# A change to a kernel

A Trainium2 kernel in raw Bass. Each change is traced through the code before it is run; then its result is given, and at the end why.

## The inputs

From the reference program:

~~~python
kernel_name = 'mk_decoder_postln_d2_seqx_r8_8e0897'
~~~

The reference program's inputs, by name, type and shape:

~~~text
x: float32 [4, 256, 256]
ctx_512: float32 [4, 512, 64]
L0_attn_Wq: float32 [256, 256]
L0_attn_Wk: float32 [256, 256]
L0_attn_Wv: float32 [256, 256]
L0_attn_Wo: float32 [256, 256]
L0_xattn_Wq: float32 [2048, 256]
L0_xattn_w_kc_q: float32 [16, 128, 192]
L0_xattn_w_kc_kv: float32 [16, 128, 64]
L0_xattn_W_qr: float32 [16, 192, 64]
L0_xattn_W_kr: float32 [16, 64, 64]
L0_xattn_Wo: float32 [256, 2048]
L0_ffn_gate_w: float32 [8, 256]
L0_ffn_w13: float32 [8, 512, 256]
L0_ffn_w2: float32 [8, 256, 256]
L0_ffn_sw1: float32 [256, 256]
L0_ffn_sw2: float32 [256, 256]
L0_ffn_sw3: float32 [256, 256]
L0_ffn_expert_bias: float32 [8]
L1_attn_w_qkv: float32 [768, 256]
L1_attn_q_norm_w: float32 [256]
L1_attn_k_norm_w: float32 [256]
L1_attn_w_o: float32 [256, 256]
L1_xattn_Wq: float32 [2048, 256]
L1_xattn_w_kc_q: float32 [16, 128, 192]
L1_xattn_w_kc_kv: float32 [16, 128, 64]
L1_xattn_W_qr: float32 [16, 192, 64]
L1_xattn_W_kr: float32 [16, 64, 64]
L1_xattn_Wo: float32 [256, 2048]
L1_ffn_gate_w: float32 [32, 256]
L1_ffn_Wg: float32 [32, 256, 96]
L1_ffn_Wu: float32 [32, 256, 96]
L1_ffn_Wd: float32 [32, 96, 256]
L1_ffn_cWg: float32 [16, 256, 128]
L1_ffn_cWu: float32 [16, 256, 128]
L1_ffn_cWd: float32 [16, 128, 256]
~~~

## The kernel

This version passes the check below. Parts that the changes do not touch are left out, as marked.

~~~python
from contextlib import ExitStack
import numpy as np
import concourse.bass as bass
from concourse import mybir
F32 = mybir.dt.float32
F32R = mybir.dt.float32r
BF16 = mybir.dt.bfloat16
I32 = mybir.dt.int32
U32 = mybir.dt.uint32
ALU = mybir.AluOpType
ACT = mybir.ActivationFunctionType
AX = mybir.AxisListType
P = 128
B, S, D = 4, 256, 256
NT = B * S // P
DC = D // P
L, DK = 512, 64
KC = L // P
H, K, DQ = 16, 128, 192
NPAIR = H // 2
UNITS = B * NPAIR * 2 * 2
# ... lines 22 to 35 left out
def program(nc, a, out):
    ctx = ExitStack()
    with ctx:
# ... lines 39 to 47 left out
        ps = [ctx.enter_context(nc.psum_tensor(f"ps{i}", [P, 512], F32)) for i in range(8)]
        def sem(name):
            return ctx.enter_context(nc.semaphore(name))
        def at(kb, n, dt=F32, pattern=None, **k):
            words = n if dt != BF16 else n // 2
            v = mem[:, int(kb * 256):int(kb * 256) + words]
            v = v if dt == F32 else v.bitcast(dt)
            return v.rearrange(pattern, **k) if pattern else v
# ... lines 56 to 58 left out
        ident = at(204, P)
        identb = at(204.5, P, BF16)
        small = at(17, 7 * 256)
        KV = at(24, B * KC * 2 * DK, pattern="p (n c d) -> p n c d", c=2, d=DK)
        KH, KL = ([rat(kb + 2 * b, L) for b in range(B)] for kb in (32, 192))
        QS = [rat(40 + 2 * h, B * S // 2) for h in range(H)]
        PW = at(72, NPAIR * D, pattern="p (g n) -> p g n", g=NPAIR)
        PR = [at(kb, L) for kb in (80, 82, 84, 86, 200, 202)]
        SB = [0, 1, 2, 7]
        CT = [at(kb, NPAIR * B * S, pattern="p (g s) -> p g s", g=NPAIR) for kb in (144, 136)]
        PT = [at(88 + 8 * i, 4 * 2 * S, pattern="p (k h s) -> p k h s", k=KC, h=2) for i in range(2)]
        AR = 104
# ... lines 71 to 77 left out
        ld = {}
        def load(eng, name, dst, src):
            ld[name] = sem("ld_" + name) if name not in ld else ld[name]
            eng.dma_start(dst, src).then_inc(ld[name], 16)
        def declare(*names):
            for n in names:
                ld[n] = sem("ld_" + n)
        declare("x", "xT", "a0qk", "a0v", "a0o", "kv", "ident", "x0fold", "x0proj")
# ... lines 86 to 90 left out
        def link(eng, s, key, ins):
            steps[key] += 1
            ins.then_inc(s, 1)
            eng.wait_ge(s, steps[key])
        a0_qk, a0_qk_ev, a0_v, a0_v_ev = sem("a0_qk"), sem("a0_qk_ev"), sem("a0_v"), sem("a0_v_ev")
# ... lines 96 to 102 stand in the diff
        x_pv, x_ctx = sem("context_psum"), sem("context_ready")
        s_out = sem("out_stored")
        raw_ld = [sem(f"raw_loaded{i}") for i in range(3)]
        q_a, q_c, q_d = sem("q_exponents"), sem("q_rounded"), sem("q_clipped")
        declare("sw", "route", "a1w", "a1tab", "a1n", "x1proj", "x1fold", "x1q", "x1tab")
# ... lines 108 to 139 left out
        A0 = [at(80 + 2 * i, DC * D, pattern="p (m f) -> p m f", m=DC) for i in range(2)]
        AT0 = [at(84 + 2 * i, DC * D, pattern="p (c e) -> p c e", c=DC) for i in range(2)]
        a0nm, a0sum, a0rec = (col(2 * B).rearrange("p (b m) -> p b m", m=2) for _ in range(3))
        SC0 = float(1.0 / np.sqrt(8))
        F0 = AR + 8
# ... lines 145 to 162 stand in the diff
        rnd_w = (at(136, 512), [at(138, 512, BF16), at(139, 512, BF16)])
        rnd_a = (at(80, 512), [at(82, 512, BF16), at(83, 512, BF16)])
        wq8 = at(112, NW8 * 512, BF16, "p (k n) -> p k n", k=NW8)
        w13T = at(136, DC * E0 * 2 * HID, BF16, "p (c n) -> p c n", c=DC)
        w2T = at(152, 2 * E0 * D, BF16, "p (c n) -> p c n", c=2)
# ... lines 168 to 208 left out
        wq_1 = at(136, H * D, pattern="p (h d) -> p h d", h=H)
        kcq_1 = at(152, H * DQ, pattern="p (h q) -> p h q", h=H)
        kckv_1 = at(164, H * DK, pattern="p (h d) -> p h d", h=H)
        wo_1 = at(168, H * D, pattern="p (h n) -> p h n", h=H)
        wqr_1 = at(184, H * DQ, pattern="p (h q) -> p h q", h=H)
        wkr_1 = at(196, H * DK, pattern="p (h d) -> p h d", h=H)
        W2 = at(104, 2 * NPAIR * 3 * DK, pattern="p (v g c d) -> p v g c d", v=2, g=NPAIR, c=3)
        AQ = at(168, DC * H * DQ, pattern="p (c n) -> p c n", c=DC)
        qtab = at(128, 2 * 3 * S, pattern="p (v c s) -> p v c s", v=2, c=3)
        QR = [at(80 + 12 * i, 3 * 2 * 512, pattern="p (c v s) -> p c v s", c=3, v=2) for i in range(2)]
        slots = nc.dram_tensor("slots", ((DUMMY + 1) * P, ROW), F32).ap()
        sums = [nc.dram_tensor(f"sums{i}", (B * S + P, D), F32).ap() for i in range(2)]
# ... lines 221 to 240 left out
        posf = at(59.5, NT * K1, pattern="p (t j) -> p t j", j=K1)
        pos = at(59.75, NT * K1).bitcast(I32).rearrange("p (t j) -> p t j", j=K1)
        counts, tiles_of, start_of, end_of, shift_of = (at(61 + 0.125 * i, 1) for i in range(5))
        from_start, from_end, inside = (at(62 + 0.25 * i, 64) for i in range(3))
        table = at(63, 4 * 64, pattern="p (k i) -> p k i", k=4)
# ... lines 246 to 251 stand in the diff
                return v.rearrange("(k p) d -> p k d", p=P)
            load(sp, "xT", XT, a["xT"])
            load(sp, "a0qk", wqk, a["a0_wqk"])
            load(sp, "a0v", wv0, a["a0_wv"])
            load(sp, "x", XW, a["x"])
            load(sp, "ident", ident, a["ident"])
# ... lines 258 to 264 stand in the diff
                load(sp, "x0proj", dst, a[name])
            load(sp, "route", gate0, a["f0_gate"])
            load(sp, "route", gate1, a["f1_gate"])
            load(sp, "route", iota, a["iota"])
            load(sp, "route", bias0, a["f0_bias"])
# ... lines 270 to 276 stand in the diff
                if k == 0:
                    sp.wait_ge(ld["route"], 80)
                    sp.dma_start(blocks_of(sums[0])[:, NT:NT + 1, :], empty_row[:, 0:D].unsqueeze(1)).then_inc(s_fill, 16)
                    sp.dma_start(blocks_of(sums[1]), empty_row[:, 0:D].unsqueeze(1).to_broadcast([P, NT + 1, D])).then_inc(s_fill, 16)
                b0, b1 = 11 * k, min(11 * k + 11, DUMMY + 1)
# ... lines 282 to 336 left out
        def _(pe):
            def keep_clock(count, bank, moving):
                for _ in range(count):
                    pe.matmul(bank, identb, moving, start=True, stop=True)
            def output_and_layernorm(n, product, router=None):
                last = n == SUBLAYERS - 1
                def transposes(t):
# ... lines 344 to 347 left out
                    for c in range(DC):
                        mm = pe.transpose(ps[4 + t % 2][:, c * P:(c + 1) * P], X[:, t, c * P:(c + 1) * P], ident)
                    mm.then_inc(xTp_ready, 1)
                def logits(t):
                    dst, gate, done, per = router
                    pe.wait_ge(xT_ready, NT * n + t + 1)
                    if t == 0:
                        pe.wait_ge(ld["route"], 80)
# ... lines 356 to 359 left out
                        mm.then_inc(done, 1)
                for t in range(NT):
                    g = NT * n + t
                    if g >= 2:
                        pe.wait_ge(y_added, g - 1)
# ... lines 365 to 370 stand in the diff
                    for t in range(NT - 2, NT + 1):
                        if t < NT:
                            transposes(t)
                        if router:
                            logits(t - 1)
            def channel_attention():
                pe.wait_ge(ld["xT"], 16)
                pe.wait_ge(ld["a0qk"], 16)
# ... lines 379 to 385 left out
                pe.wait_ge(ld["a0v"], 16)
# ... lines 387 to 403 left out
                def probs_transposed(b):
# ... lines 405 to 407 left out
                    for c in range(DC):
                        for m in range(DC):
                            mm = pe.transpose(ps[6 + b % 2][:, c * D + m * P:c * D + (m + 1) * P],
                                              A0[b % 2][:, m, c * P:(c + 1) * P], ident)
# ... lines 412 to 425 left out
                pe.wait_ge(ld["ident"], 16)
# ... lines 427 to 431 left out
            def channel_attention_out(t, bank):
                if t == 0:
                    pe.wait_ge(ld["a0o"], 16)
                pe.wait_ge(a0_o_ev, t // 2 + 1)
                for m in range(DC):
                    mm = pe.matmul(bank, oT0[:, m, t * P:(t + 1) * P], wo0[:, m, :], start=m == 0, stop=m == DC - 1)
                return mm
            def context_transposed(lay):
                pe.wait_ge(kv_rot, 2)
                for b in range(B):
                    if b >= 2:
                        pe.wait_ge(kvt_ev, B * lay + b - 1)
                    for k in range(KC):
# ... lines 445 to 484 stand in the diff
                    for p in range(2):
                        for hh in range(2):
                            h = 2 * (2 * g + p) + hh
                            mm = pe.matmul(dst[64 * hh:64 * hh + 64, p * D:(p + 1) * D], kckv[:, h, :], wo[:, h, :],
                                           start=True, stop=True)
                    mm.then_inc(fold_mm, 1)
# ... lines 491 to 497 stand in the diff
                        pe.wait_ge(x_qlo, k - 3)
                    elif half == 1:
                        pe.wait_ge(x_exp, UNITS // 2 - 3 + p)
                    for c in range(DC):
                        mm = pe.matmul(ps[SB[k % 4]][:, :], NW[:, c, p * P:(p + 1) * P],
                                       XT[:, c, half * 512:(half + 1) * 512], start=c == 0, stop=c == DC - 1)
                    mm.then_inc(x_q, 1)
            def turned_probs_wait(lay, j, eng=pe):
                if lay == 0:
                    eng.wait_ge(x_tev_a, j + 1)
                elif j % 2:
# ... lines 509 to 511 left out
            def cross_attention(lay, first, end):
                u0, g0 = UNITS * lay, UNITS // 4 * lay
                for i in range(first, end + 8):
                    if i < end:
                        if i % (UNITS // 2) == 0:
# ... lines 517 to 519 left out
                            pe.wait_ge(kvt_ev, B * lay + B)
                        g, qt, hh = i // 4, i // 2 % 2, i % 2
                        b, p = g // NPAIR, g % NPAIR
                        if i >= 4:
                            pe.wait_ge(x_exp, u0 + i - 3)
                        q = QS[2 * p + hh][:, (b % 2) * S + qt * P:(b % 2) * S + (qt + 1) * P]
# ... lines 526 to 528 left out
                    if first <= j < end:
# ... lines 530 to 532 left out
                        for k in range(KC):
                            mm = pe.transpose(ps[3 + j % 2][:, k * P:(k + 1) * P], PR[j % 6][:, k * P:(k + 1) * P], ident)
                        mm.then_inc(x_t, 1)
                    g, k = i // 4 - 2, i % 4
                    if first <= 4 * g:
                        b = g // NPAIR
# ... lines 539 to 543 left out
                        for hh in range(2):
                            mm = pe.matmul(ps[5 + g % 2][64 * hh:64 * hh + 64, 0:S], KV[:, b * KC + k, 0, :],
                                           PT[g % 2][:, k, hh, :], start=k == 0, stop=k == KC - 1)
                        if k == KC - 1:
                            mm.then_inc(x_pv, 1)
            def cross_attention_out(lay):
                def product(t, bank):
                    pe.wait_ge(x_ctx, UNITS // 4 * lay + (NPAIR if t < 2 else UNITS // 4))
                    for p in range(NPAIR):
                        mm = pe.matmul(bank, CT[lay][:, p, t * P:(t + 1) * P], PW[:, p, :], start=p == 0, stop=p == NPAIR - 1)
                    return mm
                return product
            def experts_layer0():
# ... lines 557 to 590 left out
                pe.wait_ge(ld["sw"], 48)
# ... lines 592 to 634 left out
            def experts_layer0_out(t, bank):
# ... lines 636 to 638 left out
                for c in range(2):
                    pe.matmul(bank, shT[:, c, t * P:(t + 1) * P], sw2T[:, c, :], start=c == 0, stop=False)
                for j in range(2):
                    for e in range(E0):
                        for c in range(2):
                            mm = pe.matmul(bank, HM[2 * (t // 4) + j][:, e, c, (t % 4) * P:(t % 4 + 1) * P],
                                           w2T[:, c, e * D:(e + 1) * D], start=False, stop=j == c == 1 and e == E0 - 1)
                return mm
            def window_attention():
                pe.wait_ge(ld["a1w"], 48)
                def transposes(t):
# ... lines 650 to 654 left out
                    for k, src in enumerate((SQ, SK)):
                        for c in range(8):
                            mm = pe.transpose(ps[4 + 2 * k + c // 4][:, (c % 4) * P:(c % 4 + 1) * P],
                                              src[t % 2][:, c * P:(c + 1) * P].bitcast(F32), ident)
# ... lines 659 to 676 left out
                for n in range(U1 + 6):
# ... lines 678 to 682 left out
                    if n < U1:
# ... lines 684 to 689 left out
                        rows = slice(64 * (i % 2), 64 * (i % 2) + 64)
# ... lines 691 to 703 left out
                    if 0 <= j < U1:
# ... lines 705 to 707 left out
                        for c in range(4):
                            mm = pe.transpose(ps[3 + j % 2][:, c * P:(c + 1) * P], pr1[j % 5][:, c * P:(c + 1) * P], ident)
# ... lines 710 to 726 left out
            def window_attention_out(t, bank):
                pe.wait_ge(a1_ao, 12 * (t // 2) + (12 if t % 2 else 4))
                for c in range(4):
                    mm = pe.matmul(bank, aT1[:, c, t * P:(t + 1) * P], wo1[c // 2][:, c % 2, :], start=c == 0, stop=c == 3)
                return mm
# ... lines 732 to 738 stand in the diff
                pe.wait_ge(a1_ao, U1)
                fold_outputs(bank, kckv_1, wo_1)
                pe.wait_ge(ld["x1fold"], 32)
                for g in range(NPAIR // 2):
                    for v in range(2):
                        dst, r = bank(), slice(64 * v, 64 * v + 64)
                        for p in range(2):
                            h = 2 * (2 * g + p)
                            o = 3 * DK * p
                            for c, hd, q0 in ((0, h, 0), (2, h + 1, 64)):
                                pe.matmul(dst[:, o + c * DK:o + (c + 1) * DK], wqr_1[r, hd, q0:q0 + P],
                                          wkr_1[r, hd, :], start=True, stop=True)
                            for vv in range(2):
                                rr, q0 = slice(64 * vv, 64 * vv + 64), 0 if v else P
                                mm = pe.matmul(dst[rr, o + DK:o + 2 * DK], wqr_1[rr, h + v, q0:q0 + 64],
                                               wkr_1[rr, h + v, :], start=True, stop=True)
                        mm.then_inc(fold_mm, 1)
                pe.wait_ge(ld["x1q"], 32)
                for h in range(H):
                    dst = bank()
                    for c in range(DC):
                        mm = pe.matmul(dst[:, c * DQ:(c + 1) * DQ], wq_1[:, h, c * P:(c + 1) * P], kcq_1[:, h, :],
                                       start=True, stop=True)
                    mm.then_inc(fold_mm, 1)
            def queries_layer1(half):
                def narrow(k):
                    p = k % NPAIR
# ... lines 766 to 768 left out
                    if k == NPAIR:
# ... lines 770 to 773 left out
                    dst, src = ps[4 + k % 2], QR[k % 2]
                    for v in range(2):
                        for hh, c in ((0, 0), (1, 2)):
                            pe.matmul(dst[64 * hh:64 * hh + 64, :], W2[:, v, p, c, :], src[:, c, v, :], start=v == 0, stop=False)
                    for hh in range(2):
                        mm = pe.matmul(dst[64 * hh:64 * hh + 64, :], W2[:, hh, p, 1, :], src[:, 1, hh, :], start=False, stop=True)
# ... lines 780 to 786 stand in the diff
                        q = 3 * k + ch
                        if q == 3:
                            pe.wait_ge(kvt_ev, 2 * B)
                        if q >= 4:
                            pe.wait_ge(x_rope, q - 3)
# ... lines 792 to 799 left out
                narrow((half + 1) * NPAIR - 1)
# ... lines 801 to 816 left out
            def experts_layer1():
                pe.wait_ge(e_tabs, 1)
                at_large, at_small = {}, {}
                def rows_turned(i):
# ... lines 821 to 823 left out
                    for c in range(DC):
                        mm = pe.transpose(ps[i % 2][:, c * P:(c + 1) * P], rows1[:, i % 8, c * P:(c + 1) * P], ident)
                    mm.then_inc(e_xt, 1)
                def gates(i):
# ... lines 828 to 832 left out
                    elif chunk < MIDDLE:
# ... lines 834 to 847 left out
                def acts_turned(i):
# ... lines 849 to 851 left out
                    pe.transpose(ps[4 + i % 2][0:I1, 0:P], ab1[:, i % 2, 0:I1], ident)
                    pe.transpose(ps[4 + i % 2][:, P:2 * P], ab1[:, i % 2, I1:I1 + IC1], ident).then_inc(e_t, 1)
# ... lines 854 to 861 left out
                for n in range(TILES + 2):
                    if n + 1 < TILES:
                        rows_turned(n + 1)
                    if n < TILES:
                        gates(n)
                    if 1 <= n <= TILES:
                        acts_turned(n - 1)
                    if n >= 2:
# ... lines 870 to 876 stand in the diff
            experts_layer0()
            output_and_layernorm(2, experts_layer0_out)
# ... lines 879 to 885 stand in the diff
                cross_attention(1, half * UNITS // 2, (half + 1) * UNITS // 2)
            output_and_layernorm(4, cross_attention_out(1), (lambda t: ps[RB[t // 2]][:, t % 2 * E1:(t % 2 + 1) * E1], gate1, e_log, 2))
            dispatch_layer1()
            experts_layer1()
        @block.vector
# ... lines 891 to 896 stand in the diff
                    dve.wait_ge(rstd_ready, g + 1)
                    dve.tensor_scalar(X[:, t, :], X[:, t, :], aggr[:, t, 0:1], rstd[:, t:t + 1],
                                      ALU.subtract, ALU.mult).then_inc(xn_ready, 1)
                for t in range(NT):
                    g = NT * n + t
                    if g == 0:
                        dve.wait_ge(ld["x"], 16)
                    dve.wait_ge(o_ready, g + 1)
                    dve.tensor_tensor(X[:, t, :], ps[2 + t % 2][:, 0:D], X[:, t, :], ALU.add).then_inc(y_added, 1)
                    dve.wait_ge(y_added, g + 1)
                    step(dve.bn_stats(stats, X[:, t, :]))
                    dve.bn_aggr(aggr[:, t, :], stats).then_inc(var_ready, 1)
# ... lines 909 to 914 stand in the diff
                    dve.wait_ge(a0_v, k + 1)
                    dve.tensor_copy(vT[:, k // 2, (k % 2) * 512:(k % 2 + 1) * 512], ps[2 + k % 2][:, :]).then_inc(a0_v_ev, 1)
                def neg_max(b):
                    dve.wait_ge(a0_s, b + 1)
                    sc = ps[4 + b % 2][:, :].rearrange("p (m f) -> p m f", m=DC)
# ... lines 920 to 933 left out
            def context_transposed(lay):
                for b in range(B):
# ... lines 936 to 939 left out
                    dve.tensor_tensor(KL[b], ps[6 + b % 2][:, :], KH[b].bitcast(F32), ALU.subtract).then_inc(kvt_ev, 1)
            def low_queries(k, bank):
                dve.wait_ge(x_qhi, k + 1)
                for hh in range(2):
                    r, o = slice(64 * hh, 64 * hh + 64), slice(64 - 64 * hh, 128 - 64 * hh)
# ... lines 945 to 968 stand in the diff
                    if lay == 0 and i % (UNITS // 2) == 0 and i < end:
                        for k in range(8 * (2 * i // UNITS), 8 * (2 * i // UNITS) + 8):
                            low_queries(k, SB[k % 4])
                    if i < end:
                        dve.wait_ge(x_s, u0 + i + 1)
# ... lines 974 to 995 left out
            def exponents(k, src, part=None):
                pw, st, hi, lo = blkP[k % 2], blkS[k % 2], blkC[k % 2], blkN[k % 2]
                ex = expo[k % 2]
                if part in (None, 0):
# ... lines 1000 to 1003 left out
                    step(dve.tensor_scalar(ex.bitcast(I32), src.bitcast(I32), 0x7F800000, None, ALU.bitwise_and))
                if part in (None, 1):
                    step(dve.tensor_reduce(pw, by_block(src), AX.X, ALU.max, apply_absolute_value=True))
# ... lines 1007 to 1021 left out
            def experts_layer0():
                dve.wait_ge(ld["route"], 80)
# ... lines 1024 to 1121 left out
            def window_attention():
                dve.wait_ge(ld["a1n"], 16)
                dve.wait_ge(ld["a1tab"], 32)
# ... lines 1125 to 1135 left out
                for t in range(NT + 2):
                    if t < NT:
# ... lines 1138 to 1147 left out
                        src = qh[t % 2].rearrange("p (h d) -> p h d", d=HD1)
                        rot = rb.rearrange("p (h d) -> p h d", d=HD1)
                        for lo, hi in ((0, hf), (hf, 0)):
                            last = dve.tensor_tensor(rot[:, :, lo:lo + hf], src[:, :, hi:hi + hf],
# ... lines 1152 to 1193 left out
            def fold_layer1():
                f = FOLDS0
                def copy(f, dst, src):
                    dve.wait_ge(fold_mm, f + 1)
                    dve.tensor_copy(dst, src).then_inc(fold_ev, 1)
                for g in range(NPAIR // 2):
                    copy(f, PW[:, 2 * g:2 * g + 2, :], ps[6 + f % 2][:, :].rearrange("p (a b) -> p a b", a=2))
                    f += 1
                for g in range(NPAIR // 2):
                    for v in range(2):
                        copy(f, W2[:, v, 2 * g:2 * g + 2, :, :].rearrange("p g c d -> p (g c d)"), ps[6 + f % 2][:, 0:6 * DK])
                        f += 1
                for h in range(H):
                    copy(f, AQ[:, :, h * DQ:(h + 1) * DQ], ps[6 + f % 2][:, 0:2 * DQ].rearrange("p (c q) -> p c q", c=DC))
                    f += 1
            def rotated_queries(half):
                dve.wait_ge(ld["x1tab"], 16)
                if half == 1:
                    dve.wait_ge(x_pv, UNITS // 4 + UNITS // 8)
                for k in range(half * NPAIR, (half + 1) * NPAIR):
                    if k >= 2:
                        dve.wait_ge(x_q2, k - 1)
                    for ch in range(3):
                        q = 3 * k + ch
                        dve.wait_ge(x_q1, q + 1)
                        bank = ps[SB[q % 4]]
                        for v in range(2):
                            if ch != 1:
                                last = dve.tensor_tensor(QR[k % 2][:, ch, v, :].rearrange("p (b s) -> p b s", b=2),
                                                         bank[:, :].rearrange("p (b s) -> p b s", b=2),
                                                         qtab[:, v, ch, :].unsqueeze(1).to_broadcast([P, 2, S]), ALU.mult)
                                continue
                            for hh in range(2):
                                r = slice(64 * hh, 64 * hh + 64)
                                last = dve.tensor_tensor(QR[k % 2][64 * v:64 * v + 64, 1, hh, :].rearrange("p (b s) -> p b s", b=2),
                                                         bank[r, :].rearrange("p (b s) -> p b s", b=2),
                                                         qtab[r, v, 1, :].unsqueeze(1).to_broadcast([64, 2, S]), ALU.mult)
                        last.then_inc(x_rope, 1)
                    if k % NPAIR:
                        low_queries(16 + k - 1, 4 + (k - 1) % 2)
                low_queries(16 + k, 4 + k % 2)
            def route_layer1(b):
                two = slice(2 * b, 2 * b + 2)
# ... lines 1237 to 1267 left out
            def tables_layer1():
                r = slice(0, E1)
# ... lines 1270 to 1288 left out
            def experts_layer1():
# ... lines 1290 to 1333 left out
                    step(dve.bn_stats(stats, X[:, t, :]))
                    dve.bn_aggr(aggr[:, t, :], stats).then_inc(var_ready, 1)
                    dve.wait_ge(var_ready, g + 1)
                    if t >= 1:
                        normalise(t - 1)
# ... lines 1339 to 1345 stand in the diff
            experts_layer0()
            output_and_layernorm(2)
            window_attention()
            output_and_layernorm(3)
            fold_layer1()
# ... lines 1351 to 1353 left out
                cross_attention(1, half * UNITS // 2, (half + 1) * UNITS // 2)
            output_and_layernorm(4)
            for b in range(B):
                route_layer1(b)
            tables_layer1()
# ... lines 1359 to 1368 stand in the diff
                                   ps[4 + t % 2][:, 0:D].rearrange("p (c s) -> p c s", c=DC), ACT.Copy)\
                       .then_inc(xT_ready, 1)
            def channel_attention():
                for t in range(NT):
                    act.wait_ge(a0_qk, t + 1)
                    act.activation(qk[:, t, :], ps[t % 2][:, :], ACT.Copy).then_inc(a0_qk_ev, 1)
# ... lines 1375 to 1384 left out
                for b in range(B):
# ... lines 1386 to 1388 left out
                    act.activation(oT0[:, :, b * S:(b + 1) * S],
                                   ps[b % 2][:, :].rearrange("p (m s) -> p m s", m=DC), ACT.Copy).then_inc(a0_o_ev, 1)
            def high_queries(k, bank):
                for hh in range(2):
                    r = slice(64 * hh, 64 * hh + 64)
                    last = act.activation(QS[2 * (k % NPAIR) + hh][r, :], ps[bank][r, :], ACT.Copy)
                last.then_inc(x_qhi, 1)
            def cross_attention(lay, first, end):
                u0, g0 = UNITS * lay, UNITS // 4 * lay
                for i in range(first, end + 9):
# ... lines 1399 to 1411 left out
                    if first <= j < end and (lay == 0 or j % 2 == 0):
# ... lines 1413 to 1416 left out
                        act.activation(PT[g % 2][:, :, j % 2, (j // 2 % 2) * P:(j // 2 % 2 + 1) * P],
                                       ps[3 + j % 2][:, :].rearrange("p (k s) -> p k s", k=KC), ACT.Copy)\
                           .then_inc(x_tev_a, 1)
                    g = i // 4 - 3
                    if i % 4 == 0 and first <= 4 * g:
                        b, p = g // NPAIR, g % NPAIR
                        act.wait_ge(x_pv, g0 + g + 1)
                        act.activation(CT[lay][:, p, b * S:(b + 1) * S], ps[5 + g % 2][:, 0:S], ACT.Copy).then_inc(x_ctx, 1)
            def experts_layer0():
                act.wait_ge(f_log, 1)
                act.activation(score0.rearrange("p t e -> p (t e)"), ps[0][:, 0:NT * E0], ACT.Sigmoid).then_inc(f_sig, 1)
                for f in range(NW8 // 2):
                    act.wait_ge(f_wt, f + 1)
                    dst = w13T[:, :, f * 512:(f + 1) * 512] if f < 8 else w2T[:, :, (f - 8) * 512:(f - 7) * 512]
                    act.activation(dst, ps[4 + f % 2][:, :].bitcast(BF16).rearrange("p (c n) -> p c n", c=DC), ACT.Copy)\
                       .then_inc(f_wt_ev, 1)
                for f in range(4 * E0):
                    act.wait_ge(f_mr, f + 1)
                    act.activation(mrow[:, f // 2, (f % 2) * 512:(f % 2 + 1) * 512], ps[4 + f % 2][:, :], ACT.Copy)\
                       .then_inc(f_mr_ev, 1)
                def turned(s, done, bank, ev):
                    act.wait_ge(done, s + 1)
                    act.activation(qT8[:, s, :, :], ps[bank + s % 2][:, :].bitcast(BF16).rearrange("p (c t) -> p c t", c=DC),
                                   ACT.Copy).then_inc(ev, 1)
# ... lines 1441 to 1465 left out
            def window_attention():
                def high_parts(t):
# ... lines 1468 to 1472 left out
                    for dst, o in ((q[:, :, :, 0, :], 0), (k[:, :, 0, :, :], D)):
                        src = qk1[t % 2][:, o:o + D].rearrange("p (h d) -> p h d", d=HD1).unsqueeze(2)
                        last = act.activation(dst, src.to_broadcast([P, NH1, 2, HD1]), ACT.Copy)
                    last.then_inc(a1_gh, 1)
                for t in range(NT + 2):
                    if t < NT:
# ... lines 1479 to 1483 left out
                        act.activation(V1[t][:, :, 0, :], ps[2 * (t % 2) + 1][:, 0:D].rearrange("p (h d) -> p h d", d=HD1), ACT.Copy)\
# ... lines 1485 to 1489 left out
                    if j >= 0:
                        act.wait_ge(a1_tp, j + 1)
                        for bank, dst, c in ((4, qS, 0), (5, qS, 4), (6, kS, 0)):
                            last = act.activation(dst[j // 2][:, c:c + 4, (j % 2) * P:(j % 2 + 1) * P],
                                                  ps[bank][:, :].rearrange("p (c s) -> p c s", c=4), ACT.Copy)
                        last.then_inc(a1_tev, 1)
                for n in range(U1 + 4):
# ... lines 1497 to 1510 left out
                    if 0 <= j < U1:
# ... lines 1512 to 1514 left out
                        act.activation(PTh[j % 3], ps[3 + j % 2][:, :], ACT.Copy).then_inc(a1_th, 1)
            def narrow_queries(half):
                for k in range(half * NPAIR, (half + 1) * NPAIR):
                    act.wait_ge(x_q2, k + 1)
                    high_queries(16 + k, 4 + k % 2)
            def experts_layer1():
                for b in range(B):
                    two = slice(2 * b, 2 * b + 2)
# ... lines 1523 to 1527 left out
                def rows_turned(i):
# ... lines 1529 to 1531 left out
                    act.activation(xT1[:, i % 2, :, :], ps[i % 2][:, 0:D].rearrange("p (c s) -> p c s", c=DC), ACT.Copy).then_inc(e_xte, 1)
                rows_turned(0)
                for n in range(TILES):
                    if n + 1 < TILES:
                        rows_turned(n + 1)
                    act.wait_ge(e_gu, n + 1)
                    if n >= 2:
# ... lines 1539 to 1544 stand in the diff
            experts_layer0()
            output_and_layernorm(2)
            window_attention()
            output_and_layernorm(3)
            for half in range(2):
# ... lines 1550 to 1554 left out
        def _(pool):
# ... lines 1556 to 1564 left out
            def rotate_context():
                pool.wait_ge(ld["kv"], 32)
# ... lines 1567 to 1570 left out
                hf = DK // 2
                pool.tensor_tensor(by_batch(KV[:, :, 0, :], 0, DK), by_batch(kvraw, 0, DK), table(0, 0, DK), ALU.mult)
                pool.tensor_tensor(by_batch(kvtmp, 0, hf), by_batch(kvraw, hf, DK), table(1, 0, hf), ALU.mult)
                step(pool.tensor_tensor(by_batch(kvtmp, hf, DK), by_batch(kvraw, 0, hf), table(1, hf, DK), ALU.mult))
# ... lines 1575 to 1586 left out
            def rounded(k, src, rnd, part=None):
# ... lines 1588 to 1591 left out
                if part in (None, 1):
                    step(pool.tensor_tensor(rnd[0], ex, src, ALU.add))
# ... lines 1594 to 1602 left out
            def window_attention():
                pool.wait_ge(o_ready, 3 * NT)
                pool.wait_ge(ld["a1tab"], 32)
# ... lines 1606 to 1649 left out
            pool.wait_ge(ld["ident"], 16)
            pool.tensor_copy(identb, ident).then_inc(s_identb, 1)
# ... lines 1652 to 1663 left out
def layouts(i):
    f = np.float32
    def rows(w, n=P):
        w = np.asarray(w)
        return np.ascontiguousarray(w.reshape(w.shape[0] // n, n, w.shape[1]).transpose(1, 0, 2))
    def T(w):
        return np.asarray(w).T
# ... lines 1671 to 1678 left out
    x = np.asarray(i["x"]).reshape(B * S, D)
# ... lines 1680 to 1684 left out
    o["a0_wqk"] = rows(np.concatenate([np.asarray(i["L0_attn_Wq"]), np.asarray(i["L0_attn_Wk"])], 1))
    o["a0_wv"] = rows(i["L0_attn_Wv"])
    o["a0_wo"] = rows(i["L0_attn_Wo"])
    o["ident"] = np.eye(P, dtype=f)
    o["kv"] = rows(np.asarray(i["ctx_512"]).reshape(B * L, DK))
    s, c = rope(L, DK, True)
    sg = np.concatenate([-s[:, :DK // 2], s[:, DK // 2:]], 1)
    o["kvtab"] = np.ascontiguousarray(np.stack([c, sg], 0).reshape(2, KC, P, DK).transpose(2, 0, 1, 3))
    def heads(w):
        return np.ascontiguousarray(np.asarray(w).transpose(1, 0, 2))
# ... lines 1695 to 1702 stand in the diff
        return np.ascontiguousarray(np.broadcast_to(np.asarray(v), (P,) + np.asarray(v).shape))
    o["f0_gate"], o["f1_gate"] = rows(T(i["L0_ffn_gate_w"])), rows(T(i["L1_ffn_gate_w"]))
    o["iota"] = over(np.arange(E1, dtype=f))
    o["f0_bias"] = over(i["L0_ffn_expert_bias"])
    o["f0_sw1"], o["f0_sw3"], o["f0_sw2"] = (rows(T(i[f"L0_ffn_sw{k}"])) for k in (1, 3, 2))
    w = np.concatenate([np.asarray(i["L0_ffn_w13"]).reshape(-1, D), np.asarray(i["L0_ffn_w2"]).reshape(-1, D)])
    o["f0_w"] = np.ascontiguousarray(w.reshape(-1, 2, P, D).transpose(2, 0, 1, 3)).reshape(P, -1, 2 * D)
    o["a1_wqkv"] = rows(T(i["L1_attn_w_qkv"]))
    w = T(i["L1_attn_w_o"]).reshape(4, 4, 1, HD1, D)
    o["a1_wo"] = np.ascontiguousarray(np.broadcast_to(w, (4, 4, 2, HD1, D)).reshape(4, P, D).transpose(1, 0, 2))
    o["a1_norm"] = over(np.stack([np.asarray(i["L1_attn_q_norm_w"]), np.asarray(i["L1_attn_k_norm_w"])]))
    s, c = rope(S, HD1, False)
    o["a1_rope"] = np.ascontiguousarray(np.stack([np.concatenate([c, c], 1), np.concatenate([-s, s], 1)])
# ... lines 1716 to 1718 left out
    o["a1_mask"] = np.ascontiguousarray(np.concatenate([m[:P, :P], m[P:, :]], 1))
    o["x1_wq"] = heads(np.asarray(i["L1_xattn_Wq"]).reshape(H, K, D))
    o["x1_kcq"] = heads(i["L1_xattn_w_kc_q"])
    wqr = np.asarray(i["L1_xattn_W_qr"]).transpose(2, 0, 1)
    o["x1_wqr"] = np.ascontiguousarray(np.concatenate([wqr, np.roll(wqr, -DQ // 2, axis=2)]))
    wkr = np.asarray(i["L1_xattn_W_kr"]).transpose(2, 0, 1)
    o["x1_wkr"] = np.ascontiguousarray(np.concatenate([wkr, wkr]))
    o["x1_kckv"] = heads(i["L1_xattn_w_kc_kv"])
    o["x1_wo"] = heads(T(i["L1_xattn_Wo"]).reshape(H, K, D))
    s, c = rope(S, DQ, True)
    s, hf = s.T, DQ // 2
    turned = np.concatenate([s[hf:], -s[:hf]])
    o["x1_tab"] = np.ascontiguousarray(np.stack([np.tile(c.T, (2, 1)), np.tile(turned, (2, 1))])
                                       .reshape(2, 3, P, S).transpose(2, 0, 1, 3))
    def chunks(g, u, d):
        g, u, d = (np.asarray(v) for v in (g, u, d))
        e, _, n = g.shape
# ... lines 1736 to 1738 left out
        return np.concatenate([up, down], 2)
    large = chunks(i["L1_ffn_Wg"], i["L1_ffn_Wu"], i["L1_ffn_Wd"])
    small = chunks(i["L1_ffn_cWg"], i["L1_ffn_cWu"], i["L1_ffn_cWd"])
    o["f1_w"] = np.ascontiguousarray(np.concatenate([large[0::2], large[1::2], small], 2))
# ... lines 1743 to 1745 left out
    cst[:, 272:336] = np.ascontiguousarray(np.where(k[:, None] < k[None, :], 0x3F80, 0).astype(np.uint16)).view(f)
# ... lines 1747 to 1757 left out
def kernel(**inputs):
# ... lines 1759 to 1762 left out
    for name, v in layouts(inputs).items():
        arrays[f"in_{name}_dram"] = v
        args[name] = nc.dram_tensor(f"in_{name}_dram", v.shape, mybir.dt.from_np(v.dtype), kind="ExternalInput").ap()
# ... lines 1766 to 1769 left out
    return np.ascontiguousarray(got.transpose(1, 0, 2)).reshape(B, S, D)
~~~

## The check

Each version is built for the chip and then run in the instruction-level simulator with its race detector on. The run must end, and the outputs must be finite and agree with the reference within bounds. A version can fail by a data race, a semaphore race, a deadlock, NaN or inf, wrong values, a read of memory that it has not written, or a refusal by the build. The simulator fills memory that was never written with NaN and refuses most reads of bytes that still belong to an earlier tile.

## Change 1, to the kernel above

~~~diff
--- before.py
+++ after.py
@@ -96,7 +96,7 @@
         a0_s, a0_max, a0_exp, a0_nrm = sem("a0_scores"), sem("a0_max"), sem("a0_exp"), sem("a0_normed")
         a0_t, a0_t_ev, a0_av, a0_o_ev = sem("a0_probsT"), sem("a0_probsT_ev"), sem("a0_av"), sem("a0_out_ev")
         kv_rot, kvt_mm, kvt_hi, kvt_ev = sem("kv_rotated"), sem("kvT_psum"), sem("kvT_high"), sem("kvT_ready")
-        fold_mm, fold_ev = sem("fold_psum"), sem("fold_ready")
+        fold_mm, fold_ev, fold_ev_a = sem("fold_psum"), sem("fold_ready"), sem("fold_ready_odd")
         x_q, x_qhi, x_qlo, x_rope = sem("q_psum"), sem("q_high"), sem("q_low"), sem("q_rotated")
         x_s, x_max, x_exp, x_nrm = sem("scores"), sem("neg_max"), sem("probs"), sem("probs_normed")
         x_rec, x_t, x_tev_a, x_tev_d = sem("sum_recip"), sem("probsT_psum"), sem("probsT_even"), sem("probsT_odd")
@@ -145,18 +145,20 @@
         wq_0 = at(F0, H * D, pattern="p (h d) -> p h d", h=H)
         kcqa_0 = at(F0 + 16, H * K, pattern="p (h k) -> p h k", h=H)
         kcqb_0 = at(F0 + 24, H * K, pattern="p (h k) -> p h k", h=H)
-        wqr_0 = at(F0 + 32, H * DQ, pattern="p (h q) -> p h q", h=H)
-        wkr_0 = at(F0 + 44, H * DK, pattern="p (h d) -> p h d", h=H)
+        wqr_0 = at(F0 + 32, NPAIR * DQ, pattern="p (g q) -> p g q", g=NPAIR)
+        wkr_0 = at(F0 + 44, NPAIR * DK, pattern="p (g d) -> p g d", g=NPAIR)
         kckv_0 = at(F0 + 48, H * DK, pattern="p (h d) -> p h d", h=H)
         wo_0 = at(F0 + 52, H * D, pattern="p (h n) -> p h n", h=H)
         NW = at(F0 + 68, DC * H * DK, pattern="p (c n) -> p c n", c=DC)
         T1a = at(88, H * DK, pattern="p (h d) -> p h d", h=H)
         T1b = at(92, H * DK, pattern="p (h d) -> p h d", h=H)
         T2 = at(96, H * DK, pattern="p (h d) -> p h d", h=H)
+        T2T = at(80, NPAIR * K, pattern="p (g k) -> p g k", g=NPAIR)
+        NWT = at(40, NPAIR * D, pattern="p (g n) -> p g n", g=NPAIR)
         kvraw = at(AR + 88, B * KC * DK, pattern="p (n d) -> p n d", d=DK)
         kvtmp = at(AR + 92, B * KC * DK, pattern="p (n d) -> p n d", d=DK)
         kvtab = at(100, 2 * KC * DK, pattern="p (a k d) -> p a k d", a=2, k=KC)
-        FOLDS0, FOLDS1 = 14, 28
+        FOLDS0, FOLDS1 = 20, 28
         NW8 = 24
         rawq = [at(104, 512), at(106, 512), at(140, 512)]
         expo = [at(108, 512), at(110, 512)]
@@ -246,6 +248,22 @@
         R = [at(kb, NT * D, pattern="p (t d) -> p t d", t=NT) for kb in (48, 56)]
         RB = [6, 7, 0, 1]
         block = ctx.enter_context(nc.Block())
+        def folded(k, copy):
+            src = ps[6 + k % 2]
+            if k < 2:
+                return copy(T1a[:, 8 * k:8 * k + 8, :], src[:, :].rearrange("p (h d) -> p h d", d=DK))
+            if k < 4:
+                return copy(T1b[0:64, 8 * (k - 2):8 * (k - 2) + 8, :], src[0:64, :].rearrange("p (h d) -> p h d", d=DK))
+            if k < 6:
+                return copy(T2T[:, 4 * (k - 4):4 * (k - 4) + 4, :], src[:, :].rearrange("p (g k) -> p g k", k=K))
+            if k < 8:
+                return copy(T2[:, 8 * (k - 6):8 * (k - 6) + 8, :], src[:, :].rearrange("p (h d) -> p h d", d=DK))
+            if k < 12:
+                return copy(NWT[:, 2 * (k - 8):2 * (k - 8) + 2, :], src[:, :].rearrange("p (g n) -> p g n", g=2))
+            if k < 16:
+                return copy(NW[:, :, (k - 12) * D:(k - 11) * D].rearrange("p c (g n) -> p g c n", g=2),
+                            src[:, :].rearrange("p (g c n) -> p g c n", g=2, c=DC))
+            return copy(PW[:, 2 * (k - 16):2 * (k - 16) + 2, :], src[:, :].rearrange("p (g n) -> p g n", g=2))
         @block.sync
         def _(sp):
             def blocks_of(v):
@@ -258,7 +276,7 @@
             load(sp, "kv", kvraw, a["kv"])
             load(sp, "kv", kvtab, a["kvtab"])
             load(sp, "a0o", wo0, a["a0_wo"])
-            for dst, name in ((wqr_0[0:64], "x0_wqr"), (wkr_0[0:64], "x0_wkr"), (kcqa_0, "x0_kcqa"),
+            for dst, name in ((wqr_0, "x0_wqr"), (wkr_0, "x0_wkr"), (kcqa_0, "x0_kcqa"),
                               (kcqb_0[0:64], "x0_kcqb"), (wq_0, "x0_wq")):
                 load(sp, "x0fold", dst, a[name])
             for dst, name in ((kckv_0, "x0_kckv"), (wo_0, "x0_wo")):
@@ -270,7 +288,8 @@
             load(sp, "route", cst, a["f1_cst"])
             for k in range(NW8):
                 if k == 0:
-                    sp.wait_ge(fold_ev, FOLDS0)
+                    sp.wait_ge(fold_ev, FOLDS0 // 2)
+                    sp.wait_ge(fold_ev_a, FOLDS0 // 2)
                 if k >= 3:
                     sp.wait_ge(q_c, k - 2)
                 sp.dma_start(rawq[k % 3], a["f0_w"][:, k, :]).then_inc(raw_ld[k % 3], 16)
@@ -365,6 +384,9 @@
                     product(t, ps[2 + t % 2][:, 0:D]).then_inc(o_ready, 1)
                     if t >= 2 and not last:
                         transposes(t - 2)
+                    if n == 0:
+                        fold_layer0(4 + 2 * t)
+                        fold_layer0(5 + 2 * t)
                     if t >= 3 and router:
                         logits(t - 3)
                 if not last:
@@ -445,40 +467,55 @@
                         mm = pe.transpose(ps[6 + b % 2][:, k * P:(k + 1) * P],
                                           KV[:, b * KC + k, :, :].rearrange("p c d -> p (c d)"), ident)
                     mm.then_inc(kvt_mm, 1)
-            def fold_layer0():
-                f = [0]
-                def bank():
-                    if f[0] >= 2:
-                        pe.wait_ge(fold_ev, f[0] - 1)
-                    f[0] += 1
-                    return ps[6 + (f[0] - 1) % 2]
-                pe.wait_ge(ld["x0fold"], 16 * 5)
-                pe.wait_ge(kvt_ev, B)
-                for q0, n in ((0, P), (P, DQ - P)):
-                    for g in range(2):
-                        dst = bank()
-                        for h in range(8 * g, 8 * g + 8):
-                            mm = pe.matmul(dst[0:n, (h % 8) * DK:(h % 8 + 1) * DK], wqr_0[0:64, h, q0:q0 + n],
-                                           wkr_0[0:64, h, :], start=True, stop=True)
-                        mm.then_inc(fold_mm, 1)
-                for g in range(2):
-                    dst = bank()
-                    pe.wait_ge(fold_ev, 4)
-                    for h in range(8 * g, 8 * g + 8):
-                        o = dst[:, (h % 8) * DK:(h % 8 + 1) * DK]
-                        pe.matmul(o, kcqa_0[:, h, :], T1a[:, h, :], start=True, stop=False)
-                        mm = pe.matmul(o, kcqb_0[0:64, h, :], T1b[0:64, h, :], start=False, stop=True)
-                    mm.then_inc(fold_mm, 1)
-                for c in range(DC):
-                    for g in range(2):
-                        dst = bank()
-                        pe.wait_ge(fold_ev, 6)
-                        for h in range(8 * g, 8 * g + 8):
-                            mm = pe.matmul(dst[:, (h % 8) * DK:(h % 8 + 1) * DK], wq_0[:, h, c * P:(c + 1) * P],
-                                           T2[:, h, :], start=True, stop=True)
-                        mm.then_inc(fold_mm, 1)
-                pe.wait_ge(ld["x0proj"], 32)
-                fold_outputs(bank, kckv_0, wo_0)
+            def fold_layer0(k):
+                dst = ps[6 + k % 2]
+                turn = fold_ev_a if k % 2 else fold_ev
+                if k >= 2:
+                    pe.wait_ge(turn, k // 2)
+                if k == 0:
+                    pe.wait_ge(ld["x0fold"], 16 * 5)
+                    pe.wait_ge(kvt_ev, B)
+                if k == 4:
+                    pe.wait_ge(fold_ev, 2)
+                    pe.wait_ge(fold_ev_a, 2)
+                if k == 16:
+                    pe.wait_ge(ld["x0proj"], 32)
+                if k < 4:
+                    q0, n = ((0, P), (P, DQ - P))[k // 2]
+                    for h in range(8 * (k % 2), 8 * (k % 2) + 8):
+                        r = slice(64 * (h % 2), 64 * (h % 2) + 64)
+                        mm = pe.matmul(dst[0:n, (h % 8) * DK:(h % 8 + 1) * DK], wqr_0[r, h // 2, q0:q0 + n], wkr_0[r, h // 2, :],
+                                       start=True, stop=True)
+                elif k < 6:
+                    for p in range(4 * (k - 4), 4 * (k - 4) + 4):
+                        o = slice((p % 4) * K, (p % 4 + 1) * K)
+                        for hh in range(2):
+                            pe.matmul(dst[64 * hh:64 * hh + 64, o], T1a[:, 2 * p + hh, :], kcqa_0[:, 2 * p + hh, :], start=True, stop=False)
+                        for hh in range(2):
+                            mm = pe.matmul(dst[64 * hh:64 * hh + 64, o], T1b[0:64, 2 * p + hh, :], kcqb_0[0:64, 2 * p + hh, :],
+                                           start=False, stop=True)
+                elif k < 8:
+                    pe.wait_ge(turn, 3)
+                    for p in range(4 * (k - 6), 4 * (k - 6) + 4):
+                        mm = pe.transpose(dst[:, (p % 4) * P:(p % 4 + 1) * P], T2T[:, p, :], ident)
+                elif k < 12:
+                    pe.wait_ge(fold_ev if k < 10 else fold_ev_a, 4)
+                    for p in (2 * (k - 8), 2 * (k - 8) + 1):
+                        for hh in range(2):
+                            mm = pe.matmul(dst[64 * hh:64 * hh + 64, (p % 2) * D:(p % 2 + 1) * D], T2[:, 2 * p + hh, :],
+                                           wq_0[:, 2 * p + hh, :], start=True, stop=True)
+                elif k < 16:
+                    pe.wait_ge(turn, (k - 4) // 2 + 1)
+                    for p in (2 * (k - 12), 2 * (k - 12) + 1):
+                        for c in range(DC):
+                            mm = pe.transpose(dst[:, (p % 2) * D + c * P:(p % 2) * D + (c + 1) * P], NWT[:, p, c * P:(c + 1) * P], ident)
+                else:
+                    for p in range(2):
+                        for hh in range(2):
+                            h = 2 * (2 * (k - 16) + p) + hh
+                            mm = pe.matmul(dst[64 * hh:64 * hh + 64, p * D:(p + 1) * D], kckv_0[:, h, :], wo_0[:, h, :],
+                                           start=True, stop=True)
+                mm.then_inc(fold_mm, 1)
             def fold_outputs(bank, kckv, wo):
                 for g in range(NPAIR // 2):
                     dst = bank()
@@ -491,7 +528,8 @@
             def queries_layer0(half):
                 pe.wait_ge(xT_ready, 4 * half + 4)
                 if half == 0:
-                    pe.wait_ge(fold_ev, FOLDS0)
+                    pe.wait_ge(fold_ev, FOLDS0 // 2)
+                    pe.wait_ge(fold_ev_a, FOLDS0 // 2)
                 for p in range(NPAIR):
                     k = half * NPAIR + p
                     if p >= 4:
@@ -732,7 +770,7 @@
             def fold_layer1():
                 f = [FOLDS0]
                 def bank():
-                    pe.wait_ge(fold_ev, f[0] - 1)
+                    pe.wait_ge(fold_ev, f[0] - 1 - FOLDS0 // 2)
                     f[0] += 1
                     return ps[6 + (f[0] - 1) % 2]
                 pe.wait_ge(ld["x1proj"], 32)
@@ -780,7 +818,7 @@
                     mm.then_inc(x_q2, 1)
                 pe.wait_ge(xT_ready, 3 * NT + 4 * half + 4)
                 if half == 0:
-                    pe.wait_ge(fold_ev, FOLDS0 + FOLDS1)
+                    pe.wait_ge(fold_ev, FOLDS0 // 2 + FOLDS1)
                 for k in range(half * NPAIR, (half + 1) * NPAIR):
                     p = k % NPAIR
                     for ch in range(3):
@@ -870,7 +908,8 @@
                         down(n - 2)
             channel_attention()
             context_transposed(0)
-            fold_layer0()
+            for k in range(4):
+                fold_layer0(k)
             output_and_layernorm(0, channel_attention_out)
             cross_attention(0, 0, UNITS)
             output_and_layernorm(1, cross_attention_out(0), (lambda t: ps[0][:, t * E0:(t + 1) * E0], gate0, f_log, NT))
@@ -879,7 +918,7 @@
             window_attention()
             output_and_layernorm(3, window_attention_out)
             fold_layer1()
-            pe.wait_ge(fold_ev, FOLDS0 + FOLDS1)
+            pe.wait_ge(fold_ev, FOLDS0 // 2 + FOLDS1)
             context_transposed(1)
             for half in range(2):
                 queries_layer1(half)
@@ -891,6 +930,9 @@
         def _(dve):
             def step(ins):
                 link(dve, dve_step, "dve", ins)
+            def fold_copied(k):
+                dve.wait_ge(fold_mm, k + 1)
+                folded(k, dve.tensor_copy).then_inc(fold_ev, 1)
             def output_and_layernorm(n):
                 def normalise(t):
                     g = NT * n + t
@@ -909,6 +951,8 @@
                     dve.wait_ge(var_ready, g + 1)
                     if t >= 1:
                         normalise(t - 1)
+                    if n == 0:
+                        fold_copied(4 + 2 * t)
                 normalise(NT - 1)
             def channel_attention():
                 for k in range(4):
@@ -945,24 +989,6 @@
                     q = QS[2 * (k % NPAIR) + hh]
                     last = dve.tensor_tensor(q[o, :], ps[bank][r, :], q[r, :].bitcast(F32), ALU.subtract)
                 last.then_inc(x_qlo, 1)
-            def fold_layer0():
-                f = [0]
-                def copy(dst, parts=P):
-                    dve.wait_ge(fold_mm, f[0] + 1)
-                    dve.tensor_copy(dst, ps[6 + f[0] % 2][0:parts, :].rearrange("p (a b) -> p a b", b=dst.shape[2]))\
-                       .then_inc(fold_ev, 1)
-                    f[0] += 1
-                for g in range(2):
-                    copy(T1a[:, 8 * g:8 * g + 8, :])
-                for g in range(2):
-                    copy(T1b[0:64, 8 * g:8 * g + 8, :], 64)
-                for g in range(2):
-                    copy(T2[:, 8 * g:8 * g + 8, :])
-                for c in range(DC):
-                    for g in range(2):
-                        copy(NW[:, c, g * 512:(g + 1) * 512].rearrange("p (a b) -> p a b", b=DK))
-                for g in range(NPAIR // 2):
-                    copy(PW[:, 2 * g:2 * g + 2, :])
             def cross_attention(lay, first, end):
                 u0, g0 = UNITS * lay, UNITS // 4 * lay
                 for i in range(first, end + 4):
@@ -1339,7 +1365,8 @@
                 normalise(NT - 1)
             channel_attention()
             context_transposed(0)
-            fold_layer0()
+            for k in (0, 2):
+                fold_copied(k)
             output_and_layernorm(0)
             cross_attention(0, 0, UNITS)
             output_and_layernorm(1)
@@ -1359,10 +1386,17 @@
             experts_layer1()
         @block.scalar
         def _(act):
+            def fold_copied(k):
+                act.wait_ge(fold_mm, k + 1)
+                folded(k, lambda dst, src: act.activation(dst, src, ACT.Copy)).then_inc(fold_ev_a, 1)
             def output_and_layernorm(n):
                 if n == SUBLAYERS - 1:
                     return
-                for t in range(NT):
+                for t in range(-2 if n == 0 else 0, NT):
+                    if n == 0 and t + 2 < NT:
+                        fold_copied(5 + 2 * (t + 2))
+                    if t < 0:
+                        continue
                     g = NT * n + t
                     act.wait_ge(xTp_ready, g + 1)
                     act.activation(XT[:, :, t * P:(t + 1) * P],
@@ -1539,6 +1573,8 @@
                         act.wait_ge(e_a, n - 1)
                     act.activation(sg1[:, n % 2, 0:I1 + IC1], ps[2 + n % 2][:, 0:I1 + IC1], ACT.Silu).then_inc(e_silu, 1)
             channel_attention()
+            for k in (1, 3):
+                fold_copied(k)
             output_and_layernorm(0)
             cross_attention(0, 0, UNITS)
             output_and_layernorm(1)
@@ -1695,8 +1731,10 @@
     o["x0_wq"] = heads(np.asarray(i["L0_xattn_Wq"]).reshape(H, K, D))
     kcq = np.asarray(i["L0_xattn_w_kc_q"]).transpose(2, 0, 1)
     o["x0_kcqa"], o["x0_kcqb"] = np.ascontiguousarray(kcq[:P]), np.ascontiguousarray(kcq[P:])
-    o["x0_wqr"] = np.ascontiguousarray(np.asarray(i["L0_xattn_W_qr"]).transpose(2, 0, 1))
-    o["x0_wkr"] = np.ascontiguousarray(np.asarray(i["L0_xattn_W_kr"]).transpose(2, 0, 1))
+    def stacked(w):
+        w = np.asarray(w).transpose(2, 0, 1)
+        return np.ascontiguousarray(np.concatenate([w[:, 0::2], w[:, 1::2]]))
+    o["x0_wqr"], o["x0_wkr"] = stacked(i["L0_xattn_W_qr"]), stacked(i["L0_xattn_W_kr"])
     o["x0_kckv"] = heads(i["L0_xattn_w_kc_kv"])
     o["x0_wo"] = heads(T(i["L0_xattn_Wo"]).reshape(H, K, D))
     def over(v):
~~~

### Trace

1. The diff in order.
 - Semaphore `fold_ev_a` is added.
 - `wqr_0` and `wkr_0` become 8 pairs on 128 partitions. `T2T` is placed at 80 and `NWT` at 40. `FOLDS0` goes from 14 to 20.
 - `folded(k, copy)` sends bank `ps[6+k%2]` to T1a, T1b, T2T, T2, NWT, NW or PW.
 - SP loads all of `wqr_0`/`wkr_0`. Its raw loads wait for 10 on both fold semaphores.
 - PE's `output_and_layernorm(0)` issues folds 4+2t and 5+2t.
 - `fold_layer0(k)` is rewritten, and the waits of `queries_layer0`, `fold_layer1` and `queries_layer1` are rebased.
 - DVE copies even k (`fold_ev`) and ACT copies odd k (`fold_ev_a`).
 - The host side gets `stacked`.

2. Layout. `wqr_0` is 8*192=1536 words, 6 KB at 144..150. `wkr_0` is 512 words at 156..158. Both are smaller than before. `stacked` gives (64,16,n), takes even and odd heads, and joins them on axis 0: [128,8,n]. Head h then sits at rows 64*(h%2), index h//2, which is what `wqr_0[r, h // 2, ...]` reads. Both operands start at the same partition. Five x0fold loads still give 80.

3. Folds 0..3. k=0 and 1 write 512 columns for heads 0..7 and 8..15, with M=128. k=2 and 3 use n=64, and `folded` reads `src[0:64]`. Fold 2 waits `fold_ev>=1` (copy 0) and fold 3 waits `fold_ev_a>=1` (copy 1). `kvt_ev>=B` covers the earlier readers of banks 6 and 7. No unwritten PSUM partition is copied.

4. Do alternating row halves collide? In fold 0, h=0 uses rows 0..63 and h=1 uses rows 64..127. Both write all quadrants of bank 6 at different columns. The Trainium skill's PSUM page states that two TensorE writes from different row tiles of one tiling mode into one bank × quadrant raise the collision error on silicon. This is a real hardware hazard. Before, all heads used rows 0..63. In `fold_layer1`, `dst[rr, ...]` with rr=64..127 is followed by `dst[:, ...]` from rows 0..63 in the same bank, so row groups already change within a bank × quadrant, though with M=64 against M=128. That code passes the check, but its tile shapes differ, so it does not fully settle what the check reports. Both writes are on the in-order PE queue, and their byte ranges are disjoint. The suspicion stays open as a risk.

5. Folds 4 and 5. The waits for 2 and 2 mean copies 0..3 are done. `T1a[:, h].T @ kcqa` is [64,128] and lands at partitions 64*hh. The order is hh=0 start, hh=1 start, then both stops. The PSUM page gives the cleared region as bank × written quadrants. hh=0 writes quadrants 0,1 and hh=1 writes 2,3, so neither start clears the other's open group. The next p starts after both groups finished. Values equal the transpose of the old T2.

6. Folds 6 and 7. Fold 6 needs `fold_ev>=3`, which is copies 0,2,4, giving T2T pairs 0..3. Fold 7 needs `fold_ev_a>=3`, which is copies 1,3,5, giving pairs 4..7. A transpose puts (hh,d) on columns, so copy 6 fills T2 heads 0..7 and copy 7 fills heads 8..15. Correct.

7. Folds 8..11. k=8 and 9 need heads 0..7: `fold_ev>=4` is copy 6. k=10 and 11 need heads 8..15: `fold_ev_a>=4` is copy 7. Two pairs × 256 columns fill 512. For their own banks, k=8 has even>=4 and k=9 has odd>=4. Closed by `turn, k // 2`.

8. Folds 12..19. k=12 has even>=6 (copy 10), so copy 8 is done. k=13 has odd>=6, so copy 9 is done. k=15 needs copy 11, the sixth odd one, and its bank wait is 7. Source order (g,c,n) matches the NW view `p g c n` with n=128. Pair p lands at columns 128p, heads 2p and 2p+1, as before. k=16..19 write PW pairs 0..7 after `x0proj` reaches 32.

9. Overlaps. T2T covers 80..84, which is A0. PE reads A0 in `probs_transposed`, before fold 4, and the copies wait `fold_mm>=5` and 6. MATMULs complete in order per the TensorE page, so those reads are over. PR reuses 80.. in cross attention, after the folds.
 NWT covers 40..48, which is QS[0..3]. QS is written by ACT after `x_q`, and PE first waits for 10 and 10. What channel attention keeps at 40..48 is defined in left-out lines. If `oT0` were there, product(t) for late t would read overwritten data. Nothing printed shows that, so it remains a risk.

10. Does the interleave lock?
 - PE t=0: product 0, folds 4 and 5. t=1: product 1, fold 6 (needs copy 4), fold 7 (copy 5). DVE does copy 4 in t=0, after `o_ready>=1`. ACT does copy 5 at t=-2.
 - PE t=2: waits `y_added>=1`, product 2, transposes(0), folds 8 and 9. DVE copy 6 is in t=1 with `o_ready>=2`, already given. ACT copy 7 is at t=-1. ACT at t=0 waits for fold 9 before evacuating transposes(0). PE needs no `xT_ready` to issue fold 9.
 - PE t=4: transposes(2) needs at most the evacuation of 0, which follows copy 9, issued in PE's t=2. No cycle.
 - PE t=7: folds 18 and 19. ACT takes 19 at t=5 and DVE takes 18 at t=7. ACT then does t=6 and 7 after PE's tail transposes. The loop ends.

11. Neighbouring banks. Products use 2 and 3, transposes 4 and 5, folds 6 and 7. `channel_attention_out` reads oT0, whose ACT writes precede copy 1 on ACT. `keep_clock` takes a bank, and its call is left out.

12. Later counts. After layer 0, `fold_mm`=20, `fold_ev`=10 and `fold_ev_a`=10. In `fold_layer1`, f=20 waits for 9, f=21 for 10, and f=22 for 11, which is the copy of fold 20. The last, f=47, waits for 36, the copy of fold 45. DVE waits `fold_mm>=21` first. The final wait for 38 is 10+28. The sequence f=20 → bank 6 agrees with DVE's `6 + f % 2`.

13. Raw loads. Slots 104, 106 and 140 (over `kcqb_0`, 136..144) wait for 10 and 10, later than every fold read. Cross attention's x_q bank SB[3]=7 is written after copy 19. CT[0] at 144..176 covers wqr, wkr, kckv and wo, all read before. Whether an unseen line also waits on `fold_ev` cannot be told.

14. Weighing. Counts, shapes and order close everywhere printed. The riskiest new access is the pair of row halves into one bank in folds 0..3 (step 4), which only PE's own order covers. Next is NWT at 40..48. The line that closes most reuse is `pe.wait_ge(turn, k // 2)`, together with the two waits for `FOLDS0 // 2`. The forecast is a pass, with a bank conflict as the leading alternative.

Verdict before the run: it passes the check (chance of passing: 68 in 100).

### Result

The version failed with a data race.

~~~text
PsumBankConflict: PSUM bank conflict (core 0): PE WRITE(ps6) and the earlier PE WRITE(ps6) both use PSUM bank 6, partitions 0-31, and nothing orders them: the earlier instruction is PE instruction #89 and engine PE is only synchronized with PE instructions through #88. PSUM collision: two Tensor Engine matmuls from different row tiles (stationary operands at SBUF partitions 0 and 64, tiling mode 64x128) write the same PSUM bank quadrant (partitions 0-127 and 0-127) without ordering. The PE array runs different row tiles of one tiling mode concurrently; on trn2 this is NRT error 1004 (PSUM_COLLISION) at 4 or more fp32 columns per matmul and silently wrong sums at 1-2 columns.
Prior Instruction I-1362 :  PE Matmult wait:S[kvT_ready]>=4 out=[dt.float32@ps6_set:[[512, 128], [1, 64]]] in=[dt.float32@mem_set+39936:[[53120, 64], [1, 64]], dt.float32@mem_set+36864:[[53120, 64], [1, 128]]] start_tensor_calc=True stop_tensor_calc=True tile_size=(64, 128) tile_position=(0, 0) 
Current Instruction I-1363 :  PE Matmult out=[dt.float32@ps6_set+64:[[512, 128], [1, 64]]] in=[dt.float32@mem_set+3439616:[[53120, 64], [1, 64]], dt.float32@mem_set+3436544:[[53120, 64], [1, 128]]] start_tensor_calc=True stop_tensor_calc=True tile_size=(64, 128) tile_position=(64, 0) 
~~~

## Trying a fix

Step 4 found it: I-1362 (head 0, rows 0) and I-1363 (head 1, rows 64) both write `ps6`, PE being synchronized only through #88. Folds 0 to 3 need one row half per bank: even heads in bank 6, odd heads in bank 7, copied to alternate heads.

~~~diff
--- before.py
+++ after.py
@@ -252,7 +252,7 @@
             src = ps[6 + k % 2]
             if k < 2:
-                return copy(T1a[:, 8 * k:8 * k + 8, :], src[:, :].rearrange("p (h d) -> p h d", d=DK))
+                return copy(T1a.rearrange("p (g e) d -> p g e d", e=2)[:, :, k, :], src[:, :].rearrange("p (h d) -> p h d", d=DK))
             if k < 4:
-                return copy(T1b[0:64, 8 * (k - 2):8 * (k - 2) + 8, :], src[0:64, :].rearrange("p (h d) -> p h d", d=DK))
+                return copy(T1b.rearrange("p (g e) d -> p g e d", e=2)[0:64, :, k - 2, :], src[0:64, :].rearrange("p (h d) -> p h d", d=DK))
             if k < 6:
                 return copy(T2T[:, 4 * (k - 4):4 * (k - 4) + 4, :], src[:, :].rearrange("p (g k) -> p g k", k=K))
@@ -483,7 +483,7 @@
                 if k < 4:
                     q0, n = ((0, P), (P, DQ - P))[k // 2]
-                    for h in range(8 * (k % 2), 8 * (k % 2) + 8):
-                        r = slice(64 * (h % 2), 64 * (h % 2) + 64)
-                        mm = pe.matmul(dst[0:n, (h % 8) * DK:(h % 8 + 1) * DK], wqr_0[r, h // 2, q0:q0 + n], wkr_0[r, h // 2, :],
+                    r = slice(64 * (k % 2), 64 * (k % 2) + 64)
+                    for g in range(NPAIR):
+                        mm = pe.matmul(dst[0:n, g * DK:(g + 1) * DK], wqr_0[r, g, q0:q0 + n], wkr_0[r, g, :],
                                        start=True, stop=True)
                 elif k < 6:
~~~

Each of folds 0 to 3 now uses one row half, and the wait on `turn` puts the next fold in that bank behind the copy. Fold 4 waits for all four copies, so the alternate-head order in T1a and T1b is complete before it is read; counts and space stay. Folds 4 and 5 use T1b only at row 0. The remaining risk is `NWT` at 40..48, if left-out code still reads there. A pass is likely. Chance of passing: 79 in 100.

The patched version passed the check.

The run confirms that one row half per bank clears the conflict; it was not run on a chip. This cures the fault: row tile 0 keeps to bank 6 and row tile 64 to bank 7, with no added wait. It gives up alternating the halves from one matmul to the next. `NWT` stays a guess at left-out code.

## Why change 1 failed

The rule that decides is in the message and in the Trainium skill's PSUM page: TensorE writes from different row tiles of one tiling mode must not share a bank × quadrant at the same time. Before the change every head of these folds read rows 0..63, one row tile. A chip would be harmed too: the page measured error 1004 at 4 or more fp32 columns, and these matmuls write 64.

The trace in hindsight. Step 4 left the hazard "open as a risk" because both writes are "on the in-order PE queue, and their byte ranges are disjoint". Neither helps. The TensorE page has matmuls of different row groups concurrent although they start and end in program order, and the PSUM page guards by bank × quadrant, not by address. No wait stands between h=0 and h=1, so step 14 should not have forecast a pass.

The `fold_layer1` comparison in step 4 was also left half done. There the matmuls with 128 stationary columns (M=128) of one bank keep a single `r` fixed by v: rows 0..63 for v=0 and 64..127 for v=1. The ones with M=64 pair row half `rr` with output half `rr`, so row tiles of one mode do not share a quadrant. That code was no precedent for the new lines.

The wait counts of steps 6 to 8 and 12 recount correctly. The second risk, in step 9 (NWT at 40..48), is unchanged in the patched version, and the check found no fault there.

To carry over. When a change puts small-K operands on different SBUF row tiles, list for the matmuls of one tiling mode the row tile, output bank and quadrants; different row tiles in one bank × quadrant can collide where no wait covers the earlier matmul, even with disjoint columns and in queue order.
